# A change to a kernel

A Trainium2 kernel in Tile for eight cores. Each change is traced through the code before it is run; then its result is given, and at the end why.

## The inputs

From the reference program:

~~~python
kernel_name = 'mk_decoder_preln_d1_seqx_r4_df42ec'
~~~

The reference program's inputs, by name, type and shape, before any split over the cores:

~~~text
x: bfloat16 [32, 128, 256]
ctx_1024: bfloat16 [32, 128, 256]
L0_attn_Wq: bfloat16 [256, 256]
L0_attn_Wk: bfloat16 [256, 256]
L0_attn_Wv: bfloat16 [256, 256]
L0_attn_Wo: bfloat16 [256, 256]
L0_xattn_Wi_w: bfloat16 [8, 768]
L0_xattn_Wi_b: bfloat16 [8]
L0_xattn_Wf_w: bfloat16 [8, 768]
L0_xattn_Wf_b: bfloat16 [8]
L0_xattn_gn_w: bfloat16 [256]
L0_xattn_gn_b: bfloat16 [256]
L0_ffn_router_w: bfloat16 [256, 16]
L0_ffn_router_b: bfloat16 [16]
L0_ffn_w1: bfloat16 [16, 256, 512]
L0_ffn_b1: bfloat16 [16, 512]
L0_ffn_w2: bfloat16 [16, 512, 256]
L0_ffn_b2: bfloat16 [16, 256]
~~~

## The kernel

This version passes the check below. Lines that stand in the diff are not repeated here, as marked.

~~~python
# ... lines 1 to 3 stand in the diff
from concourse import mybir
BF = mybir.dt.bfloat16
F32 = mybir.dt.float32
ACT = mybir.ActivationFunctionType
OP = mybir.AluOpType
AX = mybir.AxisListType
NB = 4
D = 256
H = 8
HD = 32
E = 16
# ... lines 15 to 20 stand in the diff
def kernel(tc, ins, outs):
    nc = tc.nc
    x, ctx = ins["x"], ins["ctx_1024"]
    out = outs[0]
    with (
# ... lines 26 to 40 stand in the diff
        for i in range(2):
            nc.sync.dma_start(out=wrow[:, i], in_=ins[names[i]][:].rearrange("(g p) d -> p g d", p=128))
        nc.scalar.preload_act_table_set("natural_log_exp_and_others")
# ... lines 44 to 65 stand in the diff
        w2 = wp.tile([128, E, 4, D], BF, name="w2")
        for e in range(0, E, 2):
            nc.sync.dma_start(out=w1[:, e:e + 2], in_=ins["L0_ffn_w1"][e:e + 2].rearrange("e (k p) i -> p e k i", p=128))
            nc.sync.dma_start(out=w2[:, e:e + 2], in_=ins["L0_ffn_w2"][e:e + 2].rearrange("e (k p) i -> p e k i", p=128))
# ... lines 70 to 93 stand in the diff
        nc.gpsimd.tensor_tensor(out=sel1[:], in0=iden3[:, :, 0, :], in1=iden3[:, :, 1, :], op=OP.add)
        nc.gpsimd.tensor_tensor(out=sel1[:], in0=sel1[:], in1=iden3[:, :, 2, :], op=OP.add)
        seln = cp.tile([128, NB, 8], BF, name="seln")
        nc.gpsimd.tensor_scalar(seln[:], sel1[:], -1.0, None, op0=OP.mult)
        pmc = cp.tile([128, 4], F32, name="pmc")
        nc.vector.tensor_reduce(out=pmc[:], in_=iden3[:].rearrange("p b c h -> p c b h"), axis=AX.XY, op=OP.add)
        pm = cp.tile([128, 2], F32, name="pm")
        nc.vector.tensor_scalar(pm[:, 0:1], pmc[:, 0:1], -1.0, None, op0=OP.add)
# ... lines 102 to 108 stand in the diff
                for g in range(2):
# ... lines 110 to 122 stand in the diff
            pt = ptile([128, 2, 128], BF, "pt")
            for k in range(2):
                nc.tensor.transpose(pt[:, k], src[:, k * 128:(k + 1) * 128], ident[:])
# ... lines 126 to 147 stand in the diff
        def ctx_m():
            for q in range(4):
# ... lines 150 to 158 stand in the diff
                in0=ctx_sb[:].rearrange("p b (h d) -> p (b h) d", d=HD),
                in1=vms[:].unsqueeze(2).to_broadcast([128, NB * H, HD]), op=OP.subtract)
        def gate_w():
            for g in range(2):
# ... lines 163 to 176 stand in the diff
                stats(x_sb[:, b, :], mv1[:, b])
            rs = rstd(mv1[:, 2 * p:2 * p + 2, 1], 2, bias=epsT[:], tag="ln1")
            for b in (2 * p, 2 * p + 1):
                nc.vector.tensor_scalar(xn[:, b], x_sb[:, b, :], mv1[:, b, 0:1], rs[:, b % 2:b % 2 + 1], op0=OP.subtract, op1=OP.mult)
        wtrans(0, vcopy)
        wtrans(1, acopy)
        for b in BS:
            transpose2(xn[:, b], xnT[b][:], acopy)
        qks, P, rsum, vts, ots = {}, {}, {}, {}, {}
        for b in BS:
# ... lines 187 to 193 stand in the diff
            ctx_t(b)
        for b in BS:
            z = ptile([128, 2, 128], F32, "z")
# ... lines 197 to 218 stand in the diff
        ctx_v()
        ctx_m()
        for b in BS:
# ... lines 222 to 228 stand in the diff
            for g in range(2):
                nc.tensor.matmul(yy[:], lhsT=ots[b][:, g], rhs=WT[:, 3, g, :], start=(g == 0), stop=(g == 1))
            nc.vector.tensor_tensor(out=x1[:, b], in0=yy[:], in1=x_sb[:, b, :], op=OP.add)
            stats(x1[:, b], mv2[:, b])
        gi = pn.tile([128, 2, 256], F32, tag="n", name="gi")
        for g in range(2):
            for b in BS:
                for c6 in range(2, 6):
                    nc.tensor.matmul(gi[:, g, 0:128], lhsT=gpad[:, g, b, c6, :], rhs=ctxT[:, c6 % 2, b, :], start=(g == 0 and b == 0 and c6 == 2), stop=False)
        for p in range(2):
            rs = rstd(mv2[:, 2 * p:2 * p + 2, 1], 2, bias=epsT[:], tag="ln2")
            for bb in (2 * p, 2 * p + 1):
                nc.vector.tensor_scalar(qn[:, bb], x1[:, bb], mv2[:, bb, 0:1], rs[:, bb % 2:bb % 2 + 1], op0=OP.subtract, op1=OP.mult)
        for b in BS:
            nc.gpsimd.tensor_tensor(out=x1g[:, b], in0=x1[:, b], in1=gnb[:], op=OP.add)
            transpose2(qn[:, b], qnT[b][:], vcopy if b % 2 else acopy)
        for g in (1, 0):
            for b in BS:
                for c6 in range(2):
# ... lines 248 to 290 stand in the diff
            def ep_mm(b, hh):
                ep = ptile([128, 4, 128], F32, "ep")
                nc.tensor.matmul(ep[:], lhsT=ident[:], rhs=cmask[:].unsqueeze(1).to_broadcast([128, 4, 128]), start=True, stop=False)
# ... lines 294 to 307 stand in the diff
                if hh == 0:
                    numt = pn.tile([128, 2, 256], F32, tag="n", name="num")
                    num[b] = numt[:].rearrange("p a b -> p (a b)")[:, 0:H * (HD + 2)].rearrange("p (h d) -> p h d", h=H)
                ct = cts.pop((b, hh))
                for q in range(4):
                    nc.tensor.matmul(num[b][:, hh * 4 + q], lhsT=ct[:, q], rhs=vaug[:, b, hh * 4 + q, :], start=True, stop=True)
                if hh == 1:
                    acopy(numS[:, b], num.pop(b))
            for i in range(len(work) + 3):
                if i < len(work):
                    ep_mm(*work[i])
                if 1 <= i <= len(work):
                    st_mm(*work[i - 1])
                if i >= 3:
                    num_mm(*work[i - 3])
        def norm():
            st = {}
            for p in range(2):
# ... lines 326 to 351 stand in the diff
                nc.vector.tensor_tensor(out=x2[:, 2 * p + 1], in0=t2[:, 1], in1=x1g[:, 2 * p + 1], op=OP.add)
            for p in range(2):
                bs = slice(2 * p, 2 * p + 2)
                for b in (2 * p + 1, 2 * p):
                    stats(x2[:, b], mv3[:, b])
                st[p] = rstd(mv3[:, bs, 1], 2, bias=epsT[:], tag="ln3")
            for b in BS:
                nc.vector.tensor_scalar(hn[:, b], x2[:, b], mv3[:, b, 0:1], st[b // 2][:, b % 2:b % 2 + 1], op0=OP.subtract, op1=OP.mult)
                transpose2(hn[:, b], hnT[:, :, b, :], acopy)
        def router():
            rl = ptile([128, NB, E], F32, "rl")
# ... lines 363 to 422 stand in the diff
                (recv,) = cc.sems
                cc.remote_dma_broadcast_einops(every[h][:], mine, remote_sem=recv, repeat="R p f -> S p R f")
# ... lines 425 to 435 stand in the diff
~~~

## The check

Each version is built for the chip and then run in the instruction-level simulator with its race detector on. The run must end, and the outputs must be finite and agree with the reference within bounds. A version can fail by a data race, a semaphore race, a deadlock, NaN or inf, wrong values, a read of memory that it has not written, or a refusal by the build. The simulator fills memory that was never written with NaN and refuses most reads of bytes that still belong to an earlier tile. Tile gives a tile its slot at its first write; tiles of one tag take their slots in the order in which the code first writes them, while other ready work may be reordered; a deadlock over slots is found when the kernel is built. The race detector takes semaphore waits and drains, with what follows from them, as order. Queue order serves between TensorE's matmuls and transposes, except in the row-tile case below; on another engine it does not order a compute instruction's write after an earlier compute instruction's read, whatever the distance. It also counts as data races, when nothing orders them, two engines on one PSUM bank and 32-partition quadrant, reads included; two matmuls from different row tiles of one tiling mode into one bank and quadrant; and two Pool instructions in which different Q7 cores both read or both write the same 16 partitions, the cores being counted from each operand's start partition. A wait on an engine's compute instruction covers its earlier compute instructions. Most reads of SBUF or PSUM bytes last written under another tensor's name are refused, padding included.

## Change 1, to the kernel above

~~~diff
--- before.py
+++ after.py
@@ -1,3 +1,4 @@
+import contextlib
 import math
 import concourse.bass as bass
 import concourse.tile as tile
@@ -15,6 +16,10 @@
 INNER = 512
 TAU = HD ** 0.5
 NEG = -1.0e30
+CAP = 256
+NS = 1024
+NT = NS // 128
+YW = 2 * CAP + NS
 def input_shard_spec():
     ax = ("core_a", "core_b", "hbm")
     return {"x": (ax, None, None), "ctx_1024": (ax, None, None)}
@@ -26,15 +31,18 @@
         tc.sbuf_pool(name="const", bufs=1) as cp,
         tc.sbuf_pool(name="wts", bufs=1) as wp,
         tc.sbuf_pool(name="keep", bufs=1) as kp,
-        tc.sbuf_pool(name="work", bufs=2) as sp,
-        tc.psum_pool(name="pf", bufs=6) as pf,
+                tc.psum_pool(name="pf", bufs=5) as pf,
         tc.psum_pool(name="pn", bufs=2) as pn,
+        tc.psum_pool(name="pa", bufs=1) as pa,
     ):
+        front = contextlib.ExitStack()
+        fp = front.enter_context(tc.sbuf_pool(name="front", bufs=1))
+        fs = front.enter_context(tc.sbuf_pool(name="fwork", bufs=2))
         def ptile(shape, dt, name):
             return pf.tile(shape, dt, tag="f", name=name)
-        x_sb = kp.tile([128, NB, D], BF, name="x_sb")
-        ctx_sb = kp.tile([128, NB, D], BF, name="ctx_sb")
-        wrow = cp.tile([128, 4, 2, D], BF, name="wrow")
+        x_sb = fp.tile([128, NB, D], BF, name="x_sb")
+        ctx_sb = fp.tile([128, NB, D], BF, name="ctx_sb")
+        wrow = fp.tile([128, 4, 2, D], BF, name="wrow")
         nc.sync.dma_start(out=x_sb[:, 0:2, :], in_=x[0:2].rearrange("b s d -> s b d"))
         names = ["L0_attn_Wq", "L0_attn_Wk", "L0_attn_Wv", "L0_attn_Wo"]
         nc.scalar.dma_start(out=x_sb[:, 2:4, :], in_=x[2:4].rearrange("b s d -> s b d"))
@@ -44,22 +52,23 @@
         nc.scalar.dma_start(out=ctx_sb[:], in_=ctx[:].rearrange("b s d -> s b d"))
         for i in range(2, 4):
             nc.sync.dma_start(out=wrow[:, i], in_=ins[names[i]][:].rearrange("(g p) d -> p g d", p=128))
-        grow = cp.tile([8, 2, 768], BF, name="grow")
+        grow = fp.tile([8, 2, 768], BF, name="grow")
         nc.sync.dma_start(out=grow[:, 0, :], in_=ins["L0_xattn_Wi_w"][:, :])
         nc.sync.dma_start(out=grow[:, 1, :], in_=ins["L0_xattn_Wf_w"][:, :])
         brow8 = cp.tile([2, 8], BF, name="brow8")
         nc.sync.dma_start(out=brow8[0:1], in_=ins["L0_xattn_Wi_b"][:].rearrange("(o h) -> o h", o=1))
         nc.sync.dma_start(out=brow8[1:2], in_=ins["L0_xattn_Wf_b"][:].rearrange("(o h) -> o h", o=1))
-        gnw = cp.tile([128, D], BF, name="gnw")
-        gnb = cp.tile([128, D], BF, name="gnb")
+        gnw = fp.tile([128, D], BF, name="gnw")
+        gnb = fp.tile([128, D], BF, name="gnb")
         nc.sync.dma_start(out=gnb[:], in_=ins["L0_xattn_gn_b"][:].partition_broadcast(128))
         nc.sync.dma_start(out=gnw[:], in_=ins["L0_xattn_gn_w"][:].partition_broadcast(128))
         rb = cp.tile([128, E], BF, name="rb")
         nc.sync.dma_start(out=rb[:], in_=ins["L0_ffn_router_b"][:].partition_broadcast(128))
         rw = cp.tile([128, 2, E], BF, name="rw")
         nc.sync.dma_start(out=rw[:], in_=ins["L0_ffn_router_w"][:].rearrange("(k p) e -> p k e", p=128))
-        b1row = cp.tile([64, 128], BF, name="b1row")
-        nc.sync.dma_start(out=b1row[:], in_=ins["L0_ffn_b1"][:].rearrange("e (m p) -> (e m) p", p=128))
+        b1row = cp.tile([128, 128], BF, name="b1row")
+        nc.gpsimd.memset(b1row[64:128], 0.0)
+        nc.sync.dma_start(out=b1row[0:64], in_=ins["L0_ffn_b1"][:].rearrange("e (m p) -> (e m) p", p=128))
         b2sb = cp.tile([16, D], BF, name="b2sb")
         nc.sync.dma_start(out=b2sb[:], in_=ins["L0_ffn_b2"][:, :])
         w1 = wp.tile([128, E, 2, INNER], BF, name="w1")
@@ -70,24 +79,24 @@
         ident = cp.tile([128, 128], BF, name="ident")
         nc.gpsimd.memset(ident[:], 0.0)
         nc.gpsimd.affine_select(out=ident[:], in_=ident[:], compare_op=OP.not_equal, fill=1.0, base=0, pattern=[[-1, 128]], channel_multiplier=1)
-        bmask = cp.tile([128, 2, 8, 16], BF, name="bmask")
+        bmask = fp.tile([128, 2, 8, 16], BF, name="bmask")
         nc.gpsimd.memset(bmask[:], 0.0)
         nc.gpsimd.affine_select(out=bmask[:], in_=bmask[:], compare_op=OP.is_ge, fill=NEG, base=0, pattern=[[0, 2], [-16, 8], [0, 16]], channel_multiplier=1)
         nc.gpsimd.affine_select(out=bmask[:], in_=bmask[:], compare_op=OP.is_ge, fill=NEG, base=15, pattern=[[0, 2], [16, 8], [0, 16]], channel_multiplier=-1)
         epsT = cp.tile([128, 1], F32, name="epsT")
         nc.vector.memset(epsT[:], 1e-5)
-        ctxM = kp.tile([128, 2, 4, NB, 128], BF, name="ctxM")
-        gpad = cp.tile([128, 2, NB, 6, 128], BF, name="gpad")
+        ctxM = fp.tile([128, 2, 4, NB, 128], BF, name="ctxM")
+        gpad = fp.tile([128, 2, NB, 6, 128], BF, name="gpad")
         nc.gpsimd.memset(gpad[:], 0.0)
         nc.vector.memset(ctxM[:], 0.0)
-        ones = cp.tile([128, 128], F32, name="ones")
+        ones = fp.tile([128, 128], F32, name="ones")
         nc.vector.memset(ones[:], 1.0)
-        identf = cp.tile([128, 128], F32, name="identf")
+        identf = fp.tile([128, 128], F32, name="identf")
         nc.gpsimd.tensor_copy(identf[:], ident[:])
-        cmask = cp.tile([128, 128], BF, name="cmask")
+        cmask = fp.tile([128, 128], BF, name="cmask")
         nc.gpsimd.memset(cmask[:], 0.0)
         nc.gpsimd.affine_select(out=cmask[:], in_=cmask[:], compare_op=OP.is_ge, fill=NEG, base=0, pattern=[[1, 128]], channel_multiplier=-1)
-        iden3 = cp.tile([128, NB, 4, 8], BF, name="iden3")
+        iden3 = fp.tile([128, NB, 4, 8], BF, name="iden3")
         nc.gpsimd.memset(iden3[:], 0.0)
         nc.gpsimd.affine_select(out=iden3[:], in_=iden3[:], compare_op=OP.not_equal, fill=1.0, base=0, pattern=[[-32, NB], [-8, 4], [-1, 8]], channel_multiplier=1)
         sel1 = cp.tile([128, NB, 8], BF, name="sel1")
@@ -102,7 +111,32 @@
         nc.vector.tensor_scalar(pm[:, 1:2], pmc[:, 2:3], -1.0, None, op0=OP.mult)
         brow = cp.tile([2, NB * 4, 8], BF, name="brow")
         nc.gpsimd.tensor_copy(brow[:], brow8[:].unsqueeze(1).to_broadcast([2, NB * 4, 8]))
-        WT = cp.tile([128, 4, 2, D], BF, name="WT")
+        i1 = fp.tile([128, CAP], F32, name="i1")
+        nc.gpsimd.iota(i1[:], pattern=[[1, CAP]], base=1, channel_multiplier=0, allow_small_or_imprecise_dtypes=True)
+        iota1 = cp.tile([128, CAP], BF, name="iota1")
+        nc.gpsimd.tensor_copy(iota1[:], i1[:])
+        iotaS = cp.tile([32, NS], F32, name="iotaS")
+        nc.gpsimd.iota(iotaS[:], pattern=[[1, NS]], base=0, channel_multiplier=0, allow_small_or_imprecise_dtypes=True)
+        slot1 = cp.tile([128, NT], F32, name="slot1")
+        nc.gpsimd.iota(slot1[:], pattern=[[128, NT]], base=1, channel_multiplier=1, allow_small_or_imprecise_dtypes=True)
+        onesB = cp.tile([128, 128], BF, name="onesB")
+        nc.gpsimd.memset(onesB[:], 1.0)
+        triS = cp.tile([128, 128], BF, name="triS")
+        nc.gpsimd.memset(triS[:], 1.0)
+        nc.gpsimd.affine_select(out=triS[:], in_=triS[:], compare_op=OP.is_gt, fill=0.0, base=0, pattern=[[1, 128]], channel_multiplier=-1)
+        rmask = cp.tile([128, NB, E], F32, name="rmask")
+        nc.gpsimd.memset(rmask[:], 1.0)
+        nc.gpsimd.memset(rmask[:, :, 0:1], 0.0)
+        lgx = kp.tile([128, NB, E + 4], F32, name="lgx")
+        nc.gpsimd.memset(lgx[:, :, E:E + 4], -3.0e38)
+        mkx = kp.tile([128, NB, E + 1], BF, name="mkx")
+        wx = kp.tile([128, NB, E + 1], BF, name="wx")
+        gx = kp.tile([128, NB, E + 1], BF, name="gx")
+        for t in (mkx, wx, gx):
+            nc.gpsimd.memset(t[:, :, 0:1], 0.0)
+        tg = kp.tile([128, NB, 3, 32], BF, name="tg")
+        nc.gpsimd.memset(tg[:], 0.0)
+        WT = fp.tile([128, 4, 2, D], BF, name="WT")
         def wtrans(i, eng):
             pt = ptile([128, 2, 2, 128], BF, "pt")
             for kd in range(2):
@@ -110,13 +144,13 @@
                     nc.tensor.transpose(pt[:, kd, g], wrow[:, i, g, kd * 128:(kd + 1) * 128], ident[:])
             eng(WT[:, i].rearrange("p k d -> p (k d)"), pt[:].rearrange("p k g o -> p (k g o)"))
         def rstd(var, n, bias=None, scale=1.0, tag="ln"):
-            ln = sp.tile([128, n], F32, tag=tag + "l", name="ln", bufs=4)
+            ln = fs.tile([128, n], F32, tag=tag + "l", name="ln", bufs=4)
             nc.scalar.activation(ln[:], var, ACT.Ln, bias=(bias if bias is not None else 0.0), scale=scale)
-            rs = sp.tile([128, n], F32, tag=tag + "r", name="rs", bufs=4)
+            rs = fs.tile([128, n], F32, tag=tag + "r", name="rs", bufs=4)
             nc.scalar.activation(rs[:], ln[:], ACT.Exp, scale=-0.5)
             return rs
         def stats(src, mv):
-            st = sp.tile([128, 6], F32, tag="st", name="st", bufs=4)
+            st = fs.tile([128, 6], F32, tag="st", name="st", bufs=4)
             nc.vector.bn_stats(out=st[:], in_=src)
             nc.vector.bn_aggr(out=mv, in_=st[:])
         def transpose2(src, dst, eng):
@@ -126,22 +160,19 @@
             eng(dst, pt[:])
         vcopy = nc.vector.tensor_copy
         acopy = nc.scalar.copy
-        hnT = kp.tile([128, 2, NB, 128], BF, name="hnT")
-        acc = kp.tile([128, NB, D], F32, name="acc")
-        gate = kp.tile([128, NB, E], F32, name="gate")
+        hnT = fp.tile([128, 2, NB, 128], BF, name="hnT")
         obf = kp.tile([128, NB, D], BF, name="obf")
-        x1 = kp.tile([128, NB, D], F32, name="x1")
-        x1g = kp.tile([128, NB, D], F32, name="x1g")
-        xn = kp.tile([128, NB, D], BF, name="xn")
-        qn = kp.tile([128, NB, D], BF, name="qn")
-        xnT = [kp.tile([128, 2, 128], BF, name=f"xnT{b}") for b in range(NB)]
-        qnT = [kp.tile([128, 2, 128], BF, name=f"qnT{b}") for b in range(NB)]
+        x1 = fp.tile([128, NB, D], F32, name="x1")
+        x1g = fp.tile([128, NB, D], F32, name="x1g")
+        xn = fp.tile([128, NB, D], BF, name="xn")
+        qn = fp.tile([128, NB, D], BF, name="qn")
+        xnT = [fp.tile([128, 2, 128], BF, name=f"xnT{b}") for b in range(NB)]
+        qnT = [fp.tile([128, 2, 128], BF, name=f"qnT{b}") for b in range(NB)]
         mv1 = kp.tile([128, NB, 2], F32, name="mv1")
         mv2 = kp.tile([128, NB, 2], F32, name="mv2")
         BS = range(NB)
-        vaug = kp.tile([128, NB, H, HD + 2], BF, name="vaug")
-        ctxT = kp.tile([128, 2, NB, 128], BF, name="ctxT")
-        b1T = cp.tile([128, 64], F32, name="b1T")
+        vaug = fp.tile([128, NB, H, HD + 2], BF, name="vaug")
+        ctxT = fp.tile([128, 2, NB, 128], BF, name="ctxT")
         gbias = cp.tile([128, 2], F32, name="gbias")
         def ctx_t(b):
             transpose2(ctx_sb[:, b], ctxT[:, :, b, :], vcopy if b % 2 else acopy)
@@ -150,9 +181,9 @@
                 (nc.vector if q < 2 else nc.gpsimd).tensor_copy(ctxM[32 * q:32 * q + 32, :, q], ctxT[32 * q:32 * q + 32])
         def ctx_v():
             nc.gpsimd.memset(vaug[:, :, :, HD:HD + 2], 1.0)
-            vm = sp.tile([128, NB * H], F32, name="vm")
+            vm = fs.tile([128, NB * H], F32, name="vm")
             nc.vector.tensor_reduce(out=vm[:], in_=ctx_sb[:].rearrange("p b (h d) -> p (b h) d", d=HD), axis=AX.X, op=OP.add)
-            vms = sp.tile([128, NB * H], F32, name="vms")
+            vms = fs.tile([128, NB * H], F32, name="vms")
             nc.vector.tensor_scalar(vms[:], vm[:], 1.0 / HD, None, op0=OP.mult)
             nc.gpsimd.tensor_tensor(
                 out=vaug[:, :, :, 0:HD].rearrange("p b h d -> p (b h) d"),
@@ -163,14 +194,12 @@
                 pt = ptile([128, 6, 8], BF, "pt")
                 for c6 in range(6):
                     nc.tensor.transpose(pt[:, c6], grow[:, g, c6 * 128:(c6 + 1) * 128], ident[0:8, 0:8])
-                gts8 = sp.tile([128, 6, 8], BF, tag="gts8", name="gts8")
+                gts8 = fs.tile([128, 6, 8], BF, tag="gts8", name="gts8")
                 acopy(gts8[:], pt[:])
                 for b in BS:
                     (vcopy if b % 2 else acopy)(gpad[:, g, b, :, 32 * b:32 * b + 32].rearrange("p c (r h) -> p c r h", h=8), gts8[:].unsqueeze(2).to_broadcast([128, 6, 4, 8]))
             pt = ptile([128, 128], BF, "pt")
-            nc.tensor.transpose(pt[:, 0:64], b1row[:], ident[0:64, 0:64])
             nc.tensor.transpose(pt[:, 64:66], brow[:].rearrange("o a h -> o (a h)"), ident[0:2, 0:2])
-            acopy(b1T[:], pt[:, 0:64])
             acopy(gbias[:], pt[:, 64:66])
         for p in range(2):
             for b in (2 * p, 2 * p + 1):
@@ -187,7 +216,7 @@
             qk = ptile([128, 2, D], F32, "qk")
             for k in range(2):
                 nc.tensor.matmul(qk[:], lhsT=xnT[b][:, k], rhs=WT[:, 0:2, k, :], start=(k == 0), stop=(k == 1))
-            qks[b] = sp.tile([128, 2, D], BF, tag="qks", name="qks", bufs=4)
+            qks[b] = fs.tile([128, 2, D], BF, tag="qks", name="qks", bufs=4)
             (acopy if b % 2 == 0 else vcopy)(qks[b][:], qk[:])
         wtrans(2, vcopy)
         for b in BS:
@@ -197,22 +226,22 @@
             nc.tensor.matmul(z[:], lhsT=ident[:], rhs=bmask[:].rearrange("p g a c -> p g (a c)"), start=True, stop=False)
             for g in range(2):
                 nc.tensor.matmul(z[:, g], lhsT=qks[b][:, 1, g * 128:(g + 1) * 128], rhs=qks[b][:, 0, g * 128:(g + 1) * 128], start=False, stop=(g == 1))
-            nm = sp.tile([128, 2], F32, tag="nm", name="nm", bufs=4)
+            nm = fs.tile([128, 2], F32, tag="nm", name="nm", bufs=4)
             nc.vector.tensor_reduce(out=nm[:], in_=z[:], axis=AX.X, op=OP.max)
-            nms = sp.tile([128, 2], F32, tag="nms", name="nms", bufs=4)
+            nms = fs.tile([128, 2], F32, tag="nms", name="nms", bufs=4)
             nc.vector.tensor_scalar(nms[:], nm[:], -0.25, None, op0=OP.mult)
-            P[b] = sp.tile([128, 2, 128], BF, tag="P", name="P", bufs=4)
-            ssum = sp.tile([128, 2], F32, tag="ssum", name="ssum", bufs=4)
+            P[b] = fs.tile([128, 2, 128], BF, tag="P", name="P", bufs=4)
+            ssum = fs.tile([128, 2], F32, tag="ssum", name="ssum", bufs=4)
             for g in range(2):
                 nc.scalar.activation(P[b][:, g], z[:, g], ACT.Exp, bias=nms[:, g:g + 1], scale=0.25, accum_out=ssum[:, g:g + 1])
-            rsum[b] = sp.tile([128, 2], F32, tag="rsum", name="rsum", bufs=4)
+            rsum[b] = fs.tile([128, 2], F32, tag="rsum", name="rsum", bufs=4)
             nc.vector.reciprocal(rsum[b][:], ssum[:])
         for b in BS:
             vt = ptile([128, 2, 128], F32, "vt")
             for g in range(2):
                 for k in range(2):
                     nc.tensor.matmul(vt[:, g], lhsT=WT[:, 2, k, g * 128:(g + 1) * 128], rhs=xnT[b][:, k], start=(k == 0), stop=(k == 1))
-            vts[b] = sp.tile([128, 2, 128], BF, tag="vts", name="vts", bufs=4)
+            vts[b] = fs.tile([128, 2, 128], BF, tag="vts", name="vts", bufs=4)
             nc.vector.tensor_tensor(out=vts[b][:], in0=vt[:], in1=rsum[b][:].unsqueeze(2).to_broadcast([128, 2, 128]), op=OP.mult)
         wtrans(3, acopy)
         gate_w()
@@ -222,7 +251,7 @@
             ot = ptile([128, 2, 128], F32, "ot")
             for g in range(2):
                 nc.tensor.matmul(ot[:, g], lhsT=P[b][:, g], rhs=vts[b][:, g], start=True, stop=True)
-            ots[b] = sp.tile([128, 2, 128], BF, tag="ots", name="ots", bufs=4)
+            ots[b] = fs.tile([128, 2, 128], BF, tag="ots", name="ots", bufs=4)
             acopy(ots[b][:], ot[:])
         for b in BS:
             yy = ptile([128, D], F32, "yy")
@@ -248,43 +277,43 @@
                     nc.tensor.matmul(gi[:, g, 0:128], lhsT=gpad[:, g, b, c6, :], rhs=qnT[b][:, c6], start=False, stop=(g == 0 and b == NB - 1 and c6 == 1))
         gif, gii = gi[:, 1, 0:128], gi[:, 0, 0:128]
         R = 128
-        fa = sp.tile([R, 128], F32, tag="fa", name="fa", bufs=1)
+        fa = fs.tile([R, 128], F32, tag="fa", name="fa", bufs=1)
         nc.scalar.activation(fa[:], gif, ACT.Abs, bias=gbias[:, 1:2])
         nc.scalar.activation(fa[:], fa[:], ACT.Exp, scale=-1.0)
         nc.scalar.activation(fa[:], fa[:], ACT.Ln, bias=1.0)
-        fm = sp.tile([R, 128], F32, tag="fm", name="fm", bufs=1)
+        fm = fs.tile([R, 128], F32, tag="fm", name="fm", bufs=1)
         nc.vector.tensor_scalar(fm[:], gif, gbias[:, 1:2], 0.0, op0=OP.add, op1=OP.min)
-        ls = sp.tile([R, 128], F32, tag="ls", name="ls", bufs=1)
+        ls = fs.tile([R, 128], F32, tag="ls", name="ls", bufs=1)
         nc.vector.tensor_tensor(out=ls[:], in0=fm[:], in1=fa[:], op=OP.subtract)
-        cs = sp.tile([R, 128], F32, tag="cs", name="cs", bufs=1)
+        cs = fs.tile([R, 128], F32, tag="cs", name="cs", bufs=1)
         nc.vector.tensor_tensor_scan(out=cs[:], data0=ones[:], data1=ls[:], initial=0.0, op0=OP.mult, op1=OP.add)
-        ng = sp.tile([R, 128], F32, tag="ng", name="ng", bufs=1)
+        ng = fs.tile([R, 128], F32, tag="ng", name="ng", bufs=1)
         nc.vector.scalar_tensor_tensor(out=ng[:], in0=cs[:], scalar=gbias[:, 0:1], in1=gii, op0=OP.subtract, op1=OP.subtract)
-        nmx = sp.tile([R, 128], F32, tag="nmx", name="nmx", bufs=1)
+        nmx = fs.tile([R, 128], F32, tag="nmx", name="nmx", bufs=1)
         nc.vector.tensor_tensor_scan(out=nmx[:], data0=ones[:], data1=ng[:], initial=3.0e38, op0=OP.mult, op1=OP.min)
         def split(src, nme, eng):
-            hi = sp.tile([R, 128], BF, tag=nme + "hi", name="hi", bufs=1)
+            hi = fs.tile([R, 128], BF, tag=nme + "hi", name="hi", bufs=1)
             eng.tensor_copy(hi[:], src[:])
-            t = sp.tile([R, 128], F32, tag=nme + "t", name="t", bufs=1)
+            t = fs.tile([R, 128], F32, tag=nme + "t", name="t", bufs=1)
             nc.vector.scalar_tensor_tensor(out=t[:], in0=hi[:], scalar=pm[:, 0:1], in1=src[:], op0=OP.mult, op1=OP.add)
-            u = sp.tile([R, 128], BF, tag=nme + "u", name="u", bufs=1)
+            u = fs.tile([R, 128], BF, tag=nme + "u", name="u", bufs=1)
             eng.tensor_copy(u[:], t[:])
-            s = sp.tile([R, 128], BF, tag=nme + "s", name="s", bufs=1)
+            s = fs.tile([R, 128], BF, tag=nme + "s", name="s", bufs=1)
             nc.vector.scalar_tensor_tensor(out=s[:], in0=u[:], scalar=pm[:, 1:2], in1=t[:], op0=OP.mult, op1=OP.add)
             return s
         gs = split(ng, "g", nc.gpsimd)
         ms = split(nmx, "m", nc.vector)
-        dd = sp.tile([R, 128], F32, tag="dd", name="dd", bufs=1)
+        dd = fs.tile([R, 128], F32, tag="dd", name="dd", bufs=1)
         nc.gpsimd.tensor_tensor(out=dd[:], in0=nmx[:], in1=cs[:], op=OP.subtract)
         dtp = ptile([128, R], F32, "dtp")
         nc.tensor.transpose(dtp[:], dd[:], identf[:])
-        emT = sp.tile([128, NB, 8], F32, tag="em", name="em", bufs=1)
+        emT = fs.tile([128, NB, 8], F32, tag="em", name="em", bufs=1)
         nc.scalar.activation(emT[:], dtp[:].rearrange("p (b c h) -> p b c h", b=NB, c=4)[:, :, 0, :], ACT.Exp)
         nc.gpsimd.tensor_scalar(emT[:], emT[:], TAU, None, op0=OP.mult)
         x2 = kp.tile([128, NB, D], F32, name="x2")
         hn = kp.tile([128, NB, D], BF, name="hn")
         mv3 = kp.tile([128, NB, 2], F32, name="mv3")
-        numS = kp.tile([128, NB, H, HD + 2], F32, name="numS")
+        numS = fp.tile([128, NB, H, HD + 2], F32, name="numS")
         def xa_ep():
             work = [(b, hh) for b in BS for hh in range(2)]
             eps, sts, cts, num = {}, {}, {}, {}
@@ -294,14 +323,14 @@
                 nc.tensor.matmul(ep[:], lhsT=gs[:], rhs=seln[:, b, hh * 4:hh * 4 + 4].unsqueeze(2).to_broadcast([128, 4, 128]), start=False, stop=False)
                 for q in range(4):
                     nc.tensor.matmul(ep[:, q], lhsT=sel1[:, b, hh * 4 + q:hh * 4 + q + 1].to_broadcast([128, 128]), rhs=ms[:], start=False, stop=(q == 3))
-                dm = sp.tile([128, 4, 128], BF, tag="dm", name="dm", bufs=4)
+                dm = fs.tile([128, 4, 128], BF, tag="dm", name="dm", bufs=4)
                 nc.scalar.activation(dm[:], ep[:], ACT.Exp)
                 eps[(b, hh)] = dm
             def st_mm(b, hh):
                 st = ptile([128, 4, 128], F32, "stp")
                 for q in range(4):
                     nc.tensor.matmul(st[:, q], lhsT=ctxM[:, hh, q, b, :], rhs=qnT[b][:, hh], start=True, stop=True)
-                ct = sp.tile([128, 4, 128], BF, tag="ct", name="ct", bufs=4)
+                ct = fs.tile([128, 4, 128], BF, tag="ct", name="ct", bufs=4)
                 nc.vector.tensor_tensor(out=ct[:], in0=st[:], in1=eps.pop((b, hh))[:], op=OP.mult)
                 cts[(b, hh)] = ct
             def num_mm(b, hh):
@@ -326,26 +355,26 @@
                 bs = slice(2 * p, 2 * p + 2)
                 num = numS[:, bs, :, 0:HD]
                 dn = numS[:, bs, :, HD]
-                sq = sp.tile([128, 2, H, HD], F32, tag="sq", name="sq")
+                sq = fs.tile([128, 2, H, HD], F32, tag="sq", name="sq")
                 nc.scalar.activation(sq[:], num, ACT.Square)
-                den = sp.tile([128, 2, H], F32, tag="den", name="den")
+                den = fs.tile([128, 2, H], F32, tag="den", name="den")
                 nc.vector.scalar_tensor_tensor(out=den[:], in0=dn, scalar=-1.0, in1=emT[:, bs], op0=OP.mult, op1=OP.max)
                 nc.vector.tensor_tensor(out=den[:], in0=dn, in1=den[:], op=OP.max)
                 nc.vector.tensor_scalar(den[:], den[:], TAU * 1e-6, (HD * 1e-5) ** 0.5, op0=OP.add, op1=OP.mult)
-                n2 = sp.tile([128, 2, H], F32, tag="n2", name="n2")
+                n2 = fs.tile([128, 2, H], F32, tag="n2", name="n2")
                 nc.vector.tensor_tensor(out=n2[:], in0=den[:], in1=den[:], op=OP.mult)
-                var = sp.tile([128, 2, H], F32, tag="var", name="var")
+                var = fs.tile([128, 2, H], F32, tag="var", name="var")
                 nc.vector.tensor_reduce(out=var[:], in_=sq[:], axis=AX.X, op=OP.add)
-                v2 = sp.tile([128, 2 * H], F32, tag="v2", name="v2")
+                v2 = fs.tile([128, 2 * H], F32, tag="v2", name="v2")
                 nc.vector.tensor_tensor(out=v2[:], in0=var[:].rearrange("p a h -> p (a h)"), in1=n2[:].rearrange("p a h -> p (a h)"), op=OP.add)
                 st[p] = rstd(v2[:], 2 * H, scale=1.0 / HD, tag="gn")
             t2s = {}
             for p in range(2):
                 bs = slice(2 * p, 2 * p + 2)
                 num = numS[:, bs, :, 0:HD]
-                t1 = sp.tile([128, 2, D], BF, tag="t1", name="t1")
+                t1 = fs.tile([128, 2, D], BF, tag="t1", name="t1")
                 nc.vector.tensor_tensor(out=t1[:].rearrange("p a (h d) -> p a h d", h=H), in0=num, in1=st[p][:].rearrange("p (a h) -> p a h", a=2).unsqueeze(3).to_broadcast([128, 2, H, HD]), op=OP.mult)
-                t2 = sp.tile([128, 2, D], BF, tag="t2", name="t2")
+                t2 = fs.tile([128, 2, D], BF, tag="t2", name="t2")
                 nc.vector.tensor_tensor(out=t2[:], in0=t1[:], in1=gnw[:].unsqueeze(1).to_broadcast([128, 2, D]), op=OP.mult)
                 t2s[p] = t2
                 nc.gpsimd.tensor_tensor(out=x2[:, 2 * p], in0=t2[:, 0], in1=x1g[:, 2 * p], op=OP.add)
@@ -363,60 +392,182 @@
             for b in BS:
                 for k in range(2):
                     nc.tensor.matmul(rl[:, b], lhsT=hnT[:, k, b, :], rhs=rw[:, k], start=(k == 0), stop=(k == 1))
-            lg = sp.tile([128, NB, E], F32, tag="lg", name="lg")
-            nc.vector.tensor_tensor(out=lg[:], in0=rl[:], in1=rb[:].unsqueeze(1).to_broadcast([128, NB, E]), op=OP.add)
-            t8 = sp.tile([128, NB, 8], F32, tag="t8", name="t8")
+            lg = lgx[:, :, 0:E]
+            nc.vector.tensor_tensor(out=lg, in0=rl[:], in1=rb[:].unsqueeze(1).to_broadcast([128, NB, E]), op=OP.add)
+            t8 = fs.tile([128, NB, 8], F32, tag="t8", name="t8")
             for b in BS:
-                nc.vector.max(out=t8[:, b], in_=lg[:, b])
-            ee = sp.tile([128, NB, E], F32, tag="ee", name="ee")
-            nc.vector.tensor_tensor(out=ee[:], in0=lg[:], in1=t8[:, :, 0:1].to_broadcast([128, NB, E]), op=OP.subtract)
+                nc.vector.max(out=t8[:, b], in_=lgx[:, b, 0:E])
+            ee = fs.tile([128, NB, E], F32, tag="ee", name="ee")
+            nc.vector.tensor_tensor(out=ee[:], in0=lg, in1=t8[:, :, 0:1].to_broadcast([128, NB, E]), op=OP.subtract)
             nc.scalar.activation(ee[:], ee[:], ACT.Exp)
-            mk = sp.tile([128, NB, E], F32, tag="mk", name="mk")
-            nc.vector.tensor_tensor(out=mk[:], in0=lg[:], in1=t8[:, :, 3:4].to_broadcast([128, NB, E]), op=OP.is_ge)
-            cc = sp.tile([128, NB, E], F32, tag="cc", name="cc")
-            nc.vector.tensor_tensor(out=cc[:], in0=mk[:], in1=ee[:], op=OP.mult)
-            cs4 = sp.tile([128, NB], F32, tag="cs4", name="cs4")
+            nc.vector.memset(t8[:, :, 4:8], -3.0e38)
+            lr = fs.tile([128, NB, E + 4], F32, tag="lr", name="lr")
+            for b in BS:
+                nc.vector.match_replace(out=lr[:, b], in_to_replace=t8[:, b], in_values=lgx[:, b], imm_value=3.0e38)
+            mk = mkx[:, :, 1:E + 1]
+            nc.vector.tensor_tensor(out=mk, in0=lg, in1=lr[:, :, 0:E], op=OP.not_equal)
+            rk = ptile([128, NB, E], F32, "rk")
+            for h in range(2):
+                a, b = 2 * h, 2 * h + 1
+                nc.tensor.matmul(rk[:, a], lhsT=triS[:], rhs=mkx[:, a, 1:E + 1], start=(h == 0), stop=False)
+                nc.tensor.matmul(rk[:, b], lhsT=triS[:], rhs=mkx[:, b, 1:E + 1], start=False, stop=False)
+                nc.tensor.matmul(rk[:, b], lhsT=onesB[:], rhs=mkx[:, a, 1:E + 1], start=False, stop=(h == 1))
+            nc.vector.scalar_tensor_tensor(out=wx[:, :, 1:E + 1], in0=rk[:], scalar=1.0, in1=mk, op0=OP.add, op1=OP.mult)
+            cinc = fs.tile([128, NB, E], F32, tag="cinc", name="cinc")
+            nc.vector.tensor_tensor_scan(out=cinc[:].rearrange("p b e -> p (b e)"), data0=rmask[:].rearrange("p b e -> p (b e)"), data1=mkf(mk), initial=0.0, op0=OP.mult, op1=OP.add)
+            cex = fs.tile([128, NB, 2, E], BF, tag="cex", name="cex")
+            nc.vector.tensor_tensor(out=cex[:], in0=cinc[:].unsqueeze(2).to_broadcast([128, NB, 2, E]), in1=mk.unsqueeze(2).to_broadcast([128, NB, 2, E]), op=OP.subtract)
+            rp = ptile([128, 2, 2, E], F32, "rp")
+            for h in range(2):
+                for t in range(2):
+                    b = 2 * h + t
+                    nc.tensor.matmul(rp[0:1, h, 0], lhsT=onesB[:, 0:1], rhs=mkx[:, b, 1:E + 1], start=(h == 0 and t == 0), stop=False)
+                    nc.tensor.matmul(rp[0:1, h, 1], lhsT=onesB[:, 0:1], rhs=cex[:, b, 0], start=False, stop=(h == 1 and t == 1))
+            nc.vector.tensor_scalar(cnt[:, 0], rp[0:1, :, 0], 1.0, None, op0=OP.max)
+            nc.vector.tensor_scalar(cnt[:, 1], rp[0:1, :, 1], float(CAP), None, op0=OP.add)
+            op_ = ptile([32, 4], F32, "op")
+            for h in range(2):
+                for t in range(2):
+                    b = 2 * h + t
+                    nc.tensor.matmul(op_[:, h:h + 1], lhsT=cex[:, b].rearrange("p r e -> p (r e)"), rhs=onesB[:, 0:1], start=(h == 0 and t == 0), stop=False)
+                    nc.tensor.matmul(op_[0:16, 2 + h:3 + h], lhsT=mkx[:, b, 0:E], rhs=onesB[:, 0:1], start=False, stop=(h == 1 and t == 1))
+            nc.vector.tensor_copy(offc[:], op_[:, 0:2])
+            nc.vector.tensor_copy(cnc[:], op_[0:16, 2:4])
+            nc.vector.tensor_tensor(out=tg[:, :, 0, 0:E], in0=wx[:, :, 1:E + 1], in1=wx[:, :, 0:E], op=OP.subtract)
+            cc = fs.tile([128, NB, E], F32, tag="cc", name="cc")
+            nc.vector.tensor_tensor(out=cc[:], in0=mk, in1=ee[:], op=OP.mult)
+            cs4 = fs.tile([128, NB], F32, tag="cs4", name="cs4")
             nc.vector.tensor_reduce(out=cs4[:], in_=cc[:], axis=AX.X, op=OP.add)
-            rc = sp.tile([128, NB], F32, tag="rc", name="rc")
+            rc = fs.tile([128, NB], F32, tag="rc", name="rc")
             nc.vector.reciprocal(rc[:], cs4[:])
-            nc.vector.tensor_tensor(out=gate[:], in0=cc[:], in1=rc[:].unsqueeze(2).to_broadcast([128, NB, E]), op=OP.mult)
-            gtp = ptile([16, NB, 128], F32, "gtp")
-            for b in BS:
-                nc.tensor.transpose(gtp[:, b], gate[:, b, :], identf[:])
-            gts = sp.tile([16, NB, 128], BF, tag="gts", name="gts")
-            vcopy(gts[:], gtp[:])
-            for p in range(2):
-                bb = ptile([128, 2, D], F32, "bb")
-                for t in range(2):
-                    nc.tensor.matmul(bb[:, t], lhsT=gts[:, 2 * p + t], rhs=b2sb[:], start=True, stop=True)
-                nc.vector.tensor_tensor(out=acc[:, 2 * p:2 * p + 2], in0=bb[:], in1=x2[:, 2 * p:2 * p + 2], op=OP.add)
+            nc.vector.tensor_tensor(out=gx[:, :, 1:E + 1], in0=cc[:], in1=rc[:].unsqueeze(2).to_broadcast([128, NB, E]), op=OP.mult)
+            gd = fs.tile([128, NB, E], F32, tag="gd", name="gd")
+            nc.gpsimd.tensor_tensor(out=gd[:], in0=gx[:, :, 1:E + 1], in1=gx[:, :, 0:E], op=OP.subtract)
+            nc.gpsimd.tensor_copy(tg[:, :, 1, 0:E], gd[:])
+            nc.gpsimd.tensor_tensor(out=tg[:, :, 1, E:2 * E], in0=gd[:], in1=tg[:, :, 1, 0:E], op=OP.subtract)
+            nc.gpsimd.tensor_copy(tg[:, :, 2, 0:E], gx[:, :, 1:E + 1])
+        def mkf(mk):
+            m = fs.tile([128, NB, E], F32, tag="mkf", name="mkf")
+            nc.gpsimd.tensor_copy(m[:], mk)
+            return m[:].rearrange("p b e -> p (b e)")
+        cnt = kp.tile([1, 2, 2, E], mybir.dt.int32, name="cnt")
+        offc = kp.tile([32, 2], F32, name="offc")
+        cnc = kp.tile([16, 2], BF, name="cnc")
         xa_ep()
         norm()
         router()
-        hms = {}
-        def up(half, e):
-            b0 = 2 * half
-            hm = sp.tile([128, 4, 256], BF, tag="hm", name="hm", bufs=3)
+        front.close()
+        back = contextlib.ExitStack()
+        mp = back.enter_context(tc.sbuf_pool(name="moe", bufs=1))
+        sp = back.enter_context(tc.sbuf_pool(name="mwork", bufs=2))
+        PE_, ACT_ = mybir.EngineType.PE, mybir.EngineType.Activation
+        Lm = {}
+        LT = [mp.tile([128, NT, CAP], BF, name=f"LT{h}") for h in range(2)]
+        S1 = [mp.tile([32, NS], BF, name=f"S1{h}") for h in range(2)]
+        wgt = [mp.tile([32, 3, CAP], BF, name=f"wgt{h}") for h in range(2)]
+        locs = [mp.tile([128, NT], F32, name=f"locs{h}") for h in range(2)]
+        ysT = [mp.tile([128, 2, YW], BF, name=f"ysT{h}") for h in range(2)]
+        every = [mp.tile([128, 8, 2 * D], BF, name=f"every{h}") for h in range(2)]
+        accp = {}
+        def build_L(h, g):
+            Lm[(h, g)] = sp.tile([128, 2, 4, CAP], BF, tag="Lm", name="Lm", bufs=6)
+            for t in range(2):
+                nc.vector.tensor_tensor(
+                    out=Lm[(h, g)][:, t], in0=iota1[:].unsqueeze(1).to_broadcast([128, 4, CAP]),
+                    in1=wx[:, 2 * h + t, 1 + 4 * g:5 + 4 * g].unsqueeze(2).to_broadcast([128, 4, CAP]), op=OP.is_equal)
+        def prep_T(h):
+            tp = ptile([32, 3, 2, 128], BF, "tp")
+            for t in range(2):
+                for k in range(3):
+                    nc.tensor.transpose(tp[:, k, t], tg[:, 2 * h + t, k], ident[:])
+            vcopy(wgt[h][:].rearrange("p k c -> p (k c)"), tp[:].rearrange("p k t c -> p (k t c)"))
+            nc.vector.tensor_scalar(S1[h][:], iotaS[:], offc[:, h:h + 1], None, op0=OP.is_ge)
+            lp = ptile([128, NT], F32, "lp")
+            for s in range(NT):
+                nc.tensor.matmul(lp[:, s:s + 1], lhsT=S1[h][0:16, s * 128:(s + 1) * 128], rhs=cnc[:, h:h + 1], start=(s == 0), stop=(s == NT - 1))
+            nc.vector.scalar_tensor_tensor(out=locs[h][:], in0=lp[:], scalar=-1.0, in1=slot1[:], op0=OP.mult, op1=OP.add)
+            accp[h] = pa.tile([128, 2, D], F32, tag="a", name="accp")
+            for t in range(2):
+                nc.tensor.matmul(accp[h][:, t], lhsT=wgt[h][0:16, 2, t * 128:(t + 1) * 128], rhs=b2sb[:], start=(t == 0), stop=False)
+        def build_LT(h, s2):
+            V = ptile([128, 2, CAP], F32, "V")
+            G = ptile([128, 2, CAP], F32, "G")
+            for i in range(2):
+                s = 2 * s2 + i
+                nc.tensor.matmul(V[:, i], lhsT=S1[h][0:16, s * 128:(s + 1) * 128], rhs=wgt[h][0:16, 0], start=(i == 0), stop=(i == 1))
+            for i in range(2):
+                s = 2 * s2 + i
+                nc.tensor.matmul(G[:, i], lhsT=S1[h][:, s * 128:(s + 1) * 128], rhs=wgt[h][:, 1], start=(i == 0), stop=(i == 1))
+            Gs = sp.tile([128, 2, CAP], BF, tag="Gs", name="Gs")
+            vcopy(Gs[:], G[:])
+            for i in range(2):
+                s = 2 * s2 + i
+                nc.vector.scalar_tensor_tensor(out=LT[h][:, s], in0=V[:, i], scalar=locs[h][:, s:s + 1], in1=Gs[:, i], op0=OP.is_equal, op1=OP.mult)
+        one = {e: nc.engines[e].to_reg(1) for e in (PE_, ACT_)}
+        c2, ccap, cyw = (nc.scalar.to_reg(v) for v in (2, CAP, YW))
+        regs = {}
+        def load_regs(h):
+            _, n_pe = nc.values_load_multi_w_load_instructions(cnt[0:1, 0, h, :], engines=[PE_], min_val=1, max_val=CAP, skip_runtime_bounds_check_because="counts of a half's 256 tokens, clamped to at least 1")
+            _, n_act = nc.values_load_multi_w_load_instructions(cnt[0:1, 0, h, :], engines=[ACT_], min_val=1, max_val=CAP, skip_runtime_bounds_check_because="counts of a half's 256 tokens, clamped to at least 1")
+            _, o_act = nc.values_load_multi_w_load_instructions(cnt[0:1, 1, h, :], engines=[ACT_], min_val=CAP, max_val=CAP + NS, skip_runtime_bounds_check_because="prefix sums of the counts")
+            regs[h] = (n_pe, n_act, o_act)
+        psh = [nc.tensor.shape_register(i) for i in range(4)]
+        ash = [nc.scalar.shape_register(i) for i in range(6)]
+        st_hm = {}
+        def stage_a(h, e):
+            n_pe, n_act, o_act = regs[h]
+            o = one[PE_]
+            q = 2 * (e % 2)
+            nc.tensor.move_shape([psh[q], psh[q + 1]], [[(o, n_pe[e]), (o, o), (o, o), (o, o)], [(0, n_pe[e]), (o, o), (o, o), (o, o)]])
+            sm, sb = psh[q], psh[q + 1]
+            xg = ptile([128, 2, CAP], F32, "xg")
+            first = True
+            for dc in range(2):
+                for t in range(2):
+                    b = 2 * h + t
+                    nc.tensor.matmul(xg[:, dc].shape_from_register(sm), lhsT=hn[:, b, dc * 128:(dc + 1) * 128], rhs=Lm[(h, e // 4)][:, t, e % 4].shape_from_register(sm), start=(t == 0), stop=(t == 1))
+            o = one[ACT_]
+            q = 3 * (e % 2)
+            A, Bi, Bo = ash[q:q + 3]
+            nc.scalar.move_shape([A, Bi, Bo], [
+                [(o, n_act[e]), (ccap, c2), (o, o), (o, o)],
+                [(o, n_act[e]), (0, c2), (ccap, c2), (o, o)],
+                [(o, n_act[e]), (o_act[e], c2), (cyw, c2), (o, o)]])
+            xgs = sp.tile([128, 2, CAP], BF, tag="xgs", name="xgs", bufs=3)
+            fl = lambda t: t[:].rearrange("p a c -> p (a c)")
+            nc.scalar.activation(fl(xgs).shape_from_register(A), fl(xg).shape_from_register(A), ACT.Copy)
+            return dict(h=h, e=e, xgs=xgs, A=A, Bi=Bi, Bo=Bo, sm=sm, sb=sb)
+        def stage_b(w):
+            h, e, sm = w["h"], w["e"], w["sm"]
+            hm = sp.tile([128, 4, CAP], BF, tag="hm", name="hm", bufs=3)
             for m2 in range(2):
-                hp = ptile([128, 2, 256], F32, "hp")
+                hp = pn.tile([128, 2, CAP], F32, tag="n", name="hp")
                 for mi in range(2):
                     m = 2 * m2 + mi
+                    em_ = 4 * e + m
+                    nc.tensor.matmul(hp[:, mi].shape_from_register(sm), lhsT=b1row[:], rhs=ident[:, em_:em_ + 1].to_broadcast([128, CAP]).shape_from_register(w["sb"]), start=True, stop=False)
                     for k in range(2):
-                        nc.tensor.matmul(hp[:, mi], lhsT=w1[:, e, k, m * 128:(m + 1) * 128], rhs=hnT[:, k, b0:b0 + 2, :], start=(k == 0), stop=(k == 1))
-                    nc.scalar.activation(hm[:, m], hp[:, mi], ACT.Gelu, bias=b1T[:, e * 4 + m:e * 4 + m + 1])
-            hms[(half, e)] = hm
-        def down(half, e):
-            b0 = 2 * half
-            hm = hms.pop((half, e))
-            yp = pn.tile([128, 2, 256], F32, tag="n", name="yp")
+                        nc.tensor.matmul(hp[:, mi].shape_from_register(sm), lhsT=w1[:, e, k, m * 128:(m + 1) * 128], rhs=w["xgs"][:, k].shape_from_register(sm), start=False, stop=(k == 1))
+                nc.scalar.activation(hm[:, 2 * m2:2 * m2 + 2].rearrange("p a c -> p (a c)").shape_from_register(w["A"]), hp[:].rearrange("p a c -> p (a c)").shape_from_register(w["A"]), ACT.Gelu)
+            w["hm"] = hm
+        def stage_c(w):
+            h, e, sm, hm = w["h"], w["e"], w["sm"], w["hm"]
+            yT = ptile([128, 2, CAP], F32, "yT")
+            for dc in range(2):
+                for m in range(4):
+                    nc.tensor.matmul(yT[:, dc].shape_from_register(sm), lhsT=w2[:, e, m, dc * 128:(dc + 1) * 128], rhs=hm[:, m].shape_from_register(sm), start=(m == 0), stop=(m == 3))
+            nc.scalar.activation(ysT[h][:].rearrange("p a c -> p (a c)").shape_from_register(w["Bo"]), yT[:].rearrange("p a c -> p (a c)").unsqueeze(1).to_broadcast([128, YW // CAP, 2 * CAP]).shape_from_register(w["Bi"]), ACT.Copy)
+        def comb(h, s):
+            tr = ptile([128, 2, 128], BF, "tr")
+            for dc in range(2):
+                nc.tensor.transpose(tr[:, dc], ysT[h][:, dc, CAP + s * 128:CAP + (s + 1) * 128], ident[:])
+            yg = sp.tile([128, D], BF, tag="yg", name="yg", bufs=3)
+            vcopy(yg[:], tr[:].rearrange("p a c -> p (a c)"))
             for t in range(2):
-                for m in range(4):
-                    nc.tensor.matmul(yp[:, t], lhsT=hm[:, m, t * 128:(t + 1) * 128], rhs=w2[:, e, m, :], start=(m == 0), stop=(m == 3))
-            for t in range(2):
-                b = b0 + t
-                dst = obf[:, b, :] if e == E - 1 else acc[:, b, :]
-                nc.vector.scalar_tensor_tensor(out=dst, in0=yp[:, t], scalar=gate[:, b, e:e + 1], in1=acc[:, b, :], op0=OP.mult, op1=OP.add)
-        every = [kp.tile([128, 8, 2 * D], BF, name=f"every{h}") for h in range(2)]
+                nc.tensor.matmul(accp[h][:, t], lhsT=LT[h][:, s, t * 128:(t + 1) * 128], rhs=yg[:], start=False, stop=(s == NT - 1 and t == 1))
+        def fin(h):
+            nc.vector.tensor_tensor(out=obf[:, 2 * h:2 * h + 2], in0=accp[h][:], in1=x2[:, 2 * h:2 * h + 2], op=OP.add)
+            send(h)
         def send(h):
             mine = obf[:, 2 * h:2 * h + 2].rearrange("p b d -> p (b d)")
             with tc.collective(replica_groups=[list(range(8))], shared_outs=[every[h][:]], sems=1) as cc:
@@ -425,11 +576,29 @@
                 cc.wait_inc(recv, 16, acquire=[every[h][:]])
             for t in range(2):
                 nc.sync.dma_start(out=out[:].rearrange("(r b) s d -> s r b d", r=8)[:, :, 2 * h + t], in_=every[h][:, :, t * D:(t + 1) * D])
-        seq = [(h, e) for h in range(2) for e in range(E)]
-        up(*seq[0])
-        for i, (h, e) in enumerate(seq):
-            if i + 1 < len(seq):
-                up(*seq[i + 1])
-            down(h, e)
-            if e == E - 1:
-                send(h)
+        for h in range(2):
+            for g in range(4):
+                build_L(h, g)
+            prep_T(h)
+            load_regs(h)
+        with tc.manual_schedule(engines={PE_, ACT_}):
+            jobs = []
+            seq = [(h, e) for h in range(2) for e in range(E)]
+            ws = {}
+            for i in range(len(seq) + 2):
+                if i < len(seq):
+                    ws[i] = stage_a(*seq[i])
+                if 0 <= i - 1 < len(seq):
+                    stage_b(ws[i - 1])
+                if 0 <= i - 2 < len(seq):
+                    stage_c(ws.pop(i - 2))
+                    h, e = seq[i - 2]
+                    if e < 4:
+                        build_LT(h, e)
+                    if h == 1 and e < NT:
+                        comb(0, e)
+            for s in range(NT):
+                comb(1, s)
+        fin(0)
+        fin(1)
+        back.close()
~~~

### Trace

1. Hunks in order.
 - Import, and the constants CAP=256, NS=1024, NT=8, YW=1536.
 - Pools: `work` goes, `pf` drops from 6 to 5, `pa` comes with bufs=1, and `front`/`fwork` sit on an ExitStack.
 - Inputs, masks and scratch move to `fp`/`fs`. `b1row` grows to 128 rows with rows 64:128 zeroed.
 - New constants: iota1, iotaS, slot1, onesB, triS, rmask. New kept tiles: lgx, mkx, wx, gx, tg.
 - `acc`, `gate`, `b1T` and the b1 transpose go.
 - Renames of `sp` to `fs` through attention, gates and norm.
 - Router: exact top-4 mask, ranks, counts `cnt`, offsets `offc`.
 - Expert part: dynamic lengths through `psh` (4) and `ash` (6), three stages, tags Lm, xgs, hm, yg, Gs, n, f, a.
 - Tail: setup for both halves, a manual schedule on PE and ACT, then `fin`.

2. PSUM room. `pf` 5, `pn` 2 and `pa` 1 make 8 banks. `accp` is 2*256*4 = 2048 bytes, V and G 2048 each, tp 3*2*128*2 = 1536. Each fits one bank.

3. SBUF in the back part: w1 and w2 are 32 KiB each, Lm 6*4 KiB, every 16 KiB, ysT 12 KiB, LT 8 KiB, S1 4 KiB, wgt 3 KiB. This is well under the roughly 208 KiB that the Trainium skill gives as usable.

4. Mask: does each token get exactly four experts? `match_replace` replaces four top values one for one, and the four entries of -3.0e38 match the four padding cells of `lgx[:, :, E:E + 4]`, written by the memset. `mk` is `lg != lr`, so four per token. A half's total is 256*4 = 1024 = NS, so offsets run from 256 to 1280, inside YW.

5. Accumulation bits. `rk` uses start only at h=0, a=0; later first writes find the bits clear and overwrite. `rp`, `op_`, `lp`, `V` and `G` follow the same idea with disjoint columns. In `hp`, mi=0 finishes before mi=1 starts, so clearing the bank's bits costs nothing. The Trainium skill's page on PSUM says that only the bits are cleared, not the data.

6. Operands. `scalar_tensor_tensor` in `build_LT` has one PSUM tensor, V, with Gs in SBUF. Pool instructions added take SBUF only. `b1row` has its lower half from the DMA and its upper half from the memset, so the K=128 read is covered.

7. Front tiles after `front.close()`: hn, x2, wx, tg, cnt, offc, cnc and obf are in `kp`. hnT, x1g and numS are not read later. No stale name is met here.

8. Slot of tag "a". `accp[0]` is first written in `prep_T(0)` and last read in `fin(0)`. `accp[1]` is first written in `prep_T(1)`, which stands before the manual block, with bufs=1. Its first matmul must wait for `fin(0)`, which needs `comb(0, 7)` inside the block at i = 16+7+2 = 25. Is that a cycle? If PE is forced to issue `prep_T(1)` entirely before the block, yes. If only the block's own instructions are chained, the seeding matmul can be held, `fin(0)` run on Vector, and the seed issued before `comb(1, 0)`. The printed lines do not show whether the block fences earlier PE work. The slot rule lets other ready work pass a waiting write. So this is a possible deadlock, not a proven one.

9. Lm, bufs=6, eight tiles: the seventh, (1, 2), waits for `stage_a` on half 0, experts 0 to 3. It is written on Vector, which is not in the manual set, so later Vector work may pass it.

10. Shape registers. `stage_a` does `q = 2 * (e % 2)` and `move_shape([psh[q], psh[q + 1]], ...)`; ACT does likewise with `q = 3 * (e % 2)`. So there are two sets. Who still reads a set when it is rewritten? The loop calls `stage_a(*seq[i])`, then `stage_b(ws[i - 1])`, then `stage_c(ws.pop(i - 2))`.
 - i=0: expert 0 fills set 0.
 - i=1: expert 1 fills set 1; `stage_b` of expert 0 reads set 0, still right.
 - i=2: expert 2 fills set 0 with n[2]; `stage_b` of expert 1 reads set 1, right; `stage_c` of expert 0 reads `w["sm"]` = psh[0] and `w["Bi"]`, `w["Bo"]` from ash[1], ash[2], which now hold n[2] and o[2].

11. Does the order save it? The block fixes PE and ACT in code order, so the rewrite at i=2 precedes `stage_c` of expert 0 on both engines. `w` stores the register objects `sm`, `Bi`, `Bo`, not the values, and `stage_c` runs no `move_shape` of its own. Nothing printed restores expert 0's lengths.

12. Consequence at i=2. `hm` of expert 0 was written by `ACT.Gelu` for n[0] columns of each 256-column row. `stage_c` reads `hm[:, m].shape_from_register(sm)` for n[2] columns. Where n[2] > n[0], the columns past n[0] are unwritten in a fresh slot of `mwork`. They are either bytes never written or bytes last written under a front tile's name; both are refused.

13. Middle trip, i=9: `stage_c` of expert 7 uses n[9]. Last trips of half 0: i=16 and 17 use half 1's experts 0 and 1 for experts 14 and 15. Trips i=32 and 33 have no `stage_a`, so only experts 14 and 15 of half 1 are right. Routing counts near 64 vary, so n[e+2] > n[e] must occur for several experts among the first, unless the counts happen to fall steadily within each parity.

14. If some trip escapes with n[e+2] ≤ n[e], its result still lands at o[e+2] instead of o[e] in `ysT`. Slots of experts 0 and 1 are never filled by anyone: columns from 256 up stay unwritten, and `comb(0, 0)` transposes them. So unwritten memory is read in any case.

15. Register count: ACT holds 2*2*16 = 64 loaded values beside constants. Whether the allocator accepts that is not shown; it stays a side risk.

16. Weighing. The shape-set reuse fails whenever the kernel runs, first as a read of unwritten `hm` columns. The `accp` slot could stop the build earlier as a deadlock, but only if the manual block fences earlier PE work, which is not shown. The forecast is a read of unwritten or foreign bytes, with a build deadlock as the main rival.

Verdict before the run: it reads memory that it has not written, or goes out of bounds (chance of passing: 5 in 100).

### Result

The version read memory that it had not written, or went out of bounds.

~~~text
concourse.bass_interp.WorkerFailure: Worker process crashed during simulation: 1 (exit code 1), 2 (exit code 1), 3 (exit code 1), 4 (exit code 1), 5 (exit code 1), 6 (exit code 1), 7 (exit code 1), 8 (exit code 1)
Worker 1 raised RuntimeError: Attempt to read data for sbuf tensor hm_1321 (id: 216) accessed memory that's potentially conflicting with
- vts_419 (line 244, id: 98)
(The other workers' errors are in this exception's `raised`, and on stderr.)
~~~

## Trying a fix

Steps 10 to 12 found this fault. The refused read of hm_1321, on bytes last written as vts_419, fits `stage_c` reading `hm[:, m]` with the length of a later expert. Each `stage_c` needs its own expert's lengths. Moving them there needs one more PE shape register and none on ACT.

~~~diff
--- before.py
+++ after.py
@@ -512,5 +512,5 @@
             _, o_act = nc.values_load_multi_w_load_instructions(cnt[0:1, 1, h, :], engines=[ACT_], min_val=CAP, max_val=CAP + NS, skip_runtime_bounds_check_because="prefix sums of the counts")
             regs[h] = (n_pe, n_act, o_act)
-        psh = [nc.tensor.shape_register(i) for i in range(4)]
+        psh = [nc.tensor.shape_register(i) for i in range(5)]
         ash = [nc.scalar.shape_register(i) for i in range(6)]
         st_hm = {}
@@ -530,8 +530,5 @@
             q = 3 * (e % 2)
             A, Bi, Bo = ash[q:q + 3]
-            nc.scalar.move_shape([A, Bi, Bo], [
-                [(o, n_act[e]), (ccap, c2), (o, o), (o, o)],
-                [(o, n_act[e]), (0, c2), (ccap, c2), (o, o)],
-                [(o, n_act[e]), (o_act[e], c2), (cyw, c2), (o, o)]])
+            nc.scalar.move_shape([A], [[(o, n_act[e]), (ccap, c2), (o, o), (o, o)]])
             xgs = sp.tile([128, 2, CAP], BF, tag="xgs", name="xgs", bufs=3)
             fl = lambda t: t[:].rearrange("p a c -> p (a c)")
@@ -552,5 +549,13 @@
             w["hm"] = hm
         def stage_c(w):
-            h, e, sm, hm = w["h"], w["e"], w["sm"], w["hm"]
+            h, e, hm = w["h"], w["e"], w["hm"]
+            n_pe, n_act, o_act = regs[h]
+            sm = psh[4]
+            o = one[PE_]
+            nc.tensor.move_shape([sm], [[(o, n_pe[e]), (o, o), (o, o), (o, o)]])
+            o = one[ACT_]
+            nc.scalar.move_shape([w["Bi"], w["Bo"]], [
+                [(o, n_act[e]), (0, c2), (ccap, c2), (o, o)],
+                [(o, n_act[e]), (o_act[e], c2), (cyw, c2), (o, o)]])
             yT = ptile([128, 2, CAP], F32, "yT")
             for dc in range(2):
~~~

Each `stage_c` now sets its own lengths and offset just before its matmuls and its copy, so `hm` is read only where `ACT.Gelu` wrote it, and all 1024 slots of `ysT` get filled. The sets of `stage_a` serve only until `stage_b` one trip later. PE holds five shape registers, fewer than the six of ACT. A second fault may hide behind the first, in the combine or in the one-bank `accp`; the one-element `move_shape` is a small risk. Chance of passing: 72 in 100.

The patched version passed the check.

The run confirms that the kernel with each `stage_c` setting its own lengths and offset passes the check; it was not run on a chip. The patch cures the fault and gives up no printed part of the change. It issues more `move_shape` calls. The PE and ACT hunks were run together, so neither is proven alone. The run met no second fault in the combine, the `accp` order or the one-element `move_shape`.

## Why change 1 failed

The code gives the deciding rule: a shape register held by reference must keep its expert's values until the last stage that uses it has been issued. Before the change, `up` and `down` passed `hm` with fixed 256-column shapes, so no length could go stale. By the code a chip would be harmed too: `yT` would be stored at o[e+2] instead of o[e]. The failing version was not run on a chip.

The trace in hindsight. The forecast was right, and steps 10 to 12 decided it.

Step 9 is right about the seventh tile and leaves out the eighth: six slots hold (0,0) to (1,1), (1,2) takes the slot of (0,0), and (1,3) takes that of (0,1) and waits for experts 4 to 7 of half 0.

The result settles step 8's doubt: the build produced a program, so the `accp` slot made no deadlock there; the same holds for step 15's registers. Both had rested on builder behaviour not printed. The patched version keeps that `accp` order and passes.

Step 13's claim that n[e+2] > n[e] must occur rested on a guess about counts; step 14 covers the other case only through half 1. Step 14 is false for half 0 in "never filled by anyone": at i=16 `stage_c` of expert 14 stores into `ysT[0]` at the offset of half 1's expert 0, which is 256, and at i=17 expert 15 stores right after it. Both come before `comb(0, 0)` at i=18, so whether a gap is left there depends on the counts. In half 1 no later `stage_a` follows, so nobody fills the slots of experts 0 and 1, and `comb(1, 0)` would read them unwritten.

To carry over. When a software pipeline keeps shape registers by reference, count the trips between `move_shape` and the last stage that uses the set, and check on every engine that no other expert rewrites the set in between.
